# A change to a kernel

A Trainium2 kernel in raw Bass. Each change is traced through the code before it is run; then its result is given, and at the end why.

## The inputs

From the reference program:

~~~python
kernel_name = 'mk_adj_resnorm_d4_adj_r2_0bdf18'
~~~

The reference program's inputs, by name, type and shape:

~~~text
x: float32 [64, 128, 256]
adj: float32 [64, 128, 128]
nodemask: float32 [64, 128]
L0_gnn_W: float32 [256, 512]
L1_gnn_Wv: float32 [256, 256]
L1_gnn_bv: float32 [256]
L1_gnn_aw: float32 [512, 1]
L1_gnn_ab: float32 [1]
L1_gnn_Wk: float32 [3, 256, 256]
L1_gnn_bk: float32 [3, 256]
L2_gnn_Wqk: float32 [256, 512]
L2_gnn_Wv: float32 [256, 256]
L3_gnn_W_qk: float32 [128, 256]
L3_gnn_W_v: float32 [256, 256]
~~~

## The kernel

This version passes the check below. Parts that the changes do not touch are left out, as marked.

~~~python
from contextlib import ExitStack
import concourse.bass as bass
from concourse import mybir
F32 = mybir.dt.float32
F16 = mybir.dt.float16
ALU = mybir.AluOpType
ACT = mybir.ActivationFunctionType
AX_X = mybir.AxisListType.X
P = 128
G = 64
D = 256
C = D // P
ATT = 64
U = 8
QUAD = 4
SCALE = 64.0
PROD = SCALE * SCALE
DEG_EPS = 1e-6
ROW_EPS = 1e-12
LN_EPS = 1e-5
SLOPE = 0.2
N_LOADS = 12
BIAS_STEP = 7
PREP_ACT = 14
PREP_DVE = 28
QUEUE = 2
class Item:
    def __init__(self, index, pos):
        self.index, self.pos = index, pos
    def ring(self, depth):
        return self.pos % depth
    def count(self, back=0):
        return self.index + (1 - back)
class Step:
    def __init__(self, index, pos):
        self.index, self.pos = index, pos
    def item(self, offset):
        if isinstance(self.index, int) and not 0 <= self.index + offset < G:
            return None
        return Item(self.index + offset, (self.pos + offset) % U)
    def at(self, index):
        return isinstance(self.index, int) and self.index == index
def run_steps(eng, lead, lag, body, first=1):
    first = max(first, -(-lag // U))
    last = (G - lead) // U
    for t in range(-lead, first * U):
        body(Step(t, t % U))
    with eng.Fori(first, last) as o:
        for v in range(U):
            body(Step(o * U + v, v))
    for t in range(last * U, G + lag):
        body(Step(t, t % U))
def wait(eng, sem, count):
    if isinstance(count, int) and count <= 0:
        return
    eng.wait_ge(sem, count)
def gnn_stack(nc, x_in, adj_in, mask_in, w0_in, wv1_in, bv1_in, aw1_in, ab1_in, wk1_in, bk1_in,
              wqk2_in, wv2_in, wqk3_in, wv3_in, out):
    with ExitStack() as ctx:
        def sb(name, shape, dt=F32):
            return ctx.enter_context(nc.sbuf_tensor(name, shape, dt))
        def sem(name):
            return ctx.enter_context(nc.semaphore(name))
# ... lines 64 to 67 left out
        deg_m = sb("deg_m", [P, G])
# ... lines 69 to 75 left out
        mask_t = sb("mask_t", [P, G])
        logit_c = sb("logit_c", [P, G])
        logit_d = sb("logit_d", [P, G])
# ... lines 79 to 84 left out
        def staged(words, where=0):
            a = 2 * at_word[where]
            at_word[where] += words
            assert at_word[where] <= G * P
            return stages[where][:, a:a + 2 * words].bitcast(F32)
# ... lines 90 to 105 left out
        def ring_of(layer, shape, dt=F32):
            size = 2 // (1 if dt == F32 else 2)
            for n in shape:
                size *= n
            at = taken[layer]
            taken[layer] += size
            flat = shared[:, at:at + size]
            flat = flat.bitcast(F32) if dt == F32 else flat
            names = "abc"[:len(shape)]
            sizes = dict(zip(names[1:], shape[1:]))
            return flat.rearrange(f"p ({' '.join(names)}) -> p {' '.join(names)}", **sizes)
# ... lines 117 to 134 left out
        alpha = ring_of(1, [2, P])
        asum = sb("asum", [P, 2, 1])
        rsum = sb("rsum", [P, 2, 1])
        rinv = sb("rinv", [P, 2, 1])
        tr = ring_of(1, [2, 2, P], F16)
        tr_t = ring_of(1, [2, 2, P], F16)
        yh = ring_of(1, [2, 2, D], F16)
        zh = ring_of(1, [2, 2, D], F16)
        hr = ring_of(1, [2, D])
        kh = ring_of(2, [2, 2, ATT], F16)
        qs = ring_of(2, [2, ATT])
        dots = sb("dots", [P, 2, QUAD])
        logits = sb("logits", [P, 2, QUAD])
        pmax = sb("pmax", [QUAD, 2, 1])
# ... lines 149 to 161 left out
        bank = [ctx.enter_context(nc.psum_tensor(f"bank{i}", [P, 512], F32)) for i in range(8)]
# ... lines 163 to 171 left out
        prep_dve = sem("prep_dve")
        prep_act = sem("prep_act")
# ... lines 174 to 178 left out
        tr0_done = sem("tr0_done")
        xa_done = sem("xa_done")
        ahi_done = sem("ahi_done")
        alo_done = sem("alo_done")
# ... lines 183 to 185 left out
        coef_done = sem("coef_done")
        hi_done = [None] + [sem(f"hi_done{n}") for n in (1, 2, 3)]
        lo_done = [None] + [sem(f"lo_done{n}") for n in (1, 2, 3)]
        trx_done = [None] + [sem(f"trx_done{n}") for n in (1, 2, 3)]
        xt_done = [None] + [sem(f"xt_done{n}") for n in (1, 2, 3)]
# ... lines 191 to 201 left out
        tt_done = sem("tt_done")
        yhi_done = sem("yhi_done")
        ylo_done = sem("ylo_done")
# ... lines 205 to 208 left out
        relu_done = sem("relu_done")
        qx_done = [None, None, sem("xm_done"), sem("qk_done")]
        ax_done = [None, None, sem("ax_done"), sem("ak_done")]
# ... lines 212 to 214 left out
        dot_done = [None, None, sem("dot_done2"), sem("dot_done3")]
# ... lines 216 to 222 left out
        pback = [None, None, sem("pback2"), sem("pback3")]
        pcol_done = [None, None, sem("pcol_done2"), sem("pcol_done3")]
        v_done = [None, None, sem("v_done2"), sem("v_done3")]
        res_done = [sem(f"res_done{n}") for n in range(4)]
        stats_done = [sem(f"stats_done{n}") for n in range(4)]
        aggr_done = [sem(f"aggr_done{n}") for n in range(4)]
        veps_done = [sem(f"veps_done{n}") for n in range(4)]
        rstd_done = [sem(f"rstd_done{n}") for n in range(4)]
        nb_done = [sem(f"nb_done{n}") for n in range(4)]
        norm_done = [sem(f"norm_done{n}") for n in range(4)]
        xt_last = [None, xwa_done, v_done[2], v_done[3]]
        RES_LAG = [1, 1, 7, 7]
        NORM_LAG = [r + 6 for r in RES_LAG]
        block = ctx.enter_context(nc.Block())
        @block.sync
        def _(sp):
            def load(q, i):
                sp.dma_start(adj[:, bass.ds(q * QUAD, QUAD), :],
                             adj_in[bass.ds(q * QUAD, QUAD)].rearrange("g n m -> n g m"))\
                    .then_inc(a_loaded[i], 16)
                sp.dma_start(x[:, bass.ds(q * QUAD, QUAD), :],
                             x_in[bass.ds(q * QUAD, QUAD)].rearrange("g n d -> n g d"))\
                    .then_inc(x_loaded[i], 16)
            for i in range(QUEUE):
                load(i, i)
            with sp.Fori(1, G // QUAD // QUEUE) as r:
                for i in range(QUEUE):
                    sp.wait_ge(a_loaded[i], 16 * r)
                    sp.wait_ge(x_loaded[i], 16 * r)
                    load(r * QUEUE + i, i)
            with sp.Fori(0, G // 2) as h:
                sp.wait_ge(norm_done[3], 2 * h + 2)
                sp.dma_start(out[bass.ds(h * 2, 2)].rearrange("g n d -> n g d"),
                             x[:, bass.ds(h * 2, 2), :]).then_inc(stored, 16)
            sp.wait_ge(stored, 16 * (G // 2))
        @block.gpsimd
        def _(pool):
            nc.gpsimd.memset(ident[:], 0.0).then_inc(ident_ready, 1)
            nc.gpsimd.memset(ident16[:], 0.0).then_inc(ident_ready, 1)
            pool.wait_ge(ident_ready, 2)
            for m in (ident, ident16):
                nc.gpsimd.affine_select(out=m[:], in_=m[:], compare_op=ALU.not_equal, fill=1.0, base=0,
                                        pattern=[[-1, P]], channel_multiplier=1).then_inc(ident_ready, 1)
            nc.gpsimd.memset(minus_half[:], -0.5).then_inc(pool_ready, 1)
            pool.wait_ge(pool_ready, 1)
            nc.gpsimd.tensor_tensor(rstd[:, 0, :], minus_half[:], minus_half[:], ALU.mult).then_inc(pool_ready, 1)
            pool.wait_ge(pool_ready, 2)
            def inverse_root(n, g):
                if g is None or g.pos % QUAD != QUAD - 1:
                    return
                r = g.ring(8) // QUAD
                wait(pool, veps_done[n], g.count())
                if n and isinstance(g.index, int) and g.index < U:
                    pool.wait_ge(norm_done[n - 1], G)
                wait(pool, norm_done[n], g.count(8))
                nc.gpsimd.tensor_tensor(rstd[:, r, :], veps[:, r, :], minus_half[:], ALU.pow)\
                    .then_inc(rstd_done[n], QUAD)
            def step0(s):
                if g := s.item(3):
                    if g.pos % QUAD == 0:
                        pool.wait_ge(x_loaded[g.pos // QUAD], (g.index - g.pos) * 2 + 16)
                    wait(pool, tr0_done, g.count(2))
                    nc.gpsimd.tensor_copy(x_fixed[:, g.ring(2), :], x[:, g.index, :])\
                        .then_inc(x_fixed_done, 1)
                inverse_root(0, s.item(-RES_LAG[0] - 1))
            run_steps(pool, 3, RES_LAG[0] + 1, step0, first=2)
            for n in (1, 2, 3):
                lead = 4 if n == 1 else 3
                def step(s, n=n, lead=lead):
                    if g := s.item(lead):
                        wait(pool, hi_done[n], g.count())
                        wait(pool, (trx_done if n == 1 else ax_done if n == 2 else trx_done)[n], g.count(4))
                        nc.gpsimd.tensor_tensor(lo[:, g.ring(4), :], x[:, g.index, :], hi[:, g.ring(4), :],
                                                ALU.subtract).then_inc(lo_done[n], 1)
                    inverse_root(n, s.item(-RES_LAG[n] - 1))
                run_steps(pool, lead, RES_LAG[n] + 1, step, first=2)
        @block.scalar
        def _(act):
            act.dma_start(w0_nat, w0_in.rearrange("(c p) f -> p c f", p=P)).then_inc(w0_loaded, 16)
            act.dma_start(mask_nat[0:G, :], mask_in).then_inc(w0_loaded, 16)
            loads = [
                (rows[:, 0:2 * D], aw1_in.rearrange("(a n) -> a n", a=1)),
# ... lines 305 to 317 left out
            act.wait_ge(prep_pe, 1)
            nc.scalar.activation(w0[:, 0, :], bank[0][:], ACT.Copy).then_inc(prep_act, 1)
            nc.scalar.activation(w0[:, 1, :], bank[1][:], ACT.Copy).then_inc(prep_act, 1)
            nc.scalar.activation(mask_t[:], bank[7][:, 0:G], ACT.Copy).then_inc(prep_act, 1)
            act.wait_ge(prep_act, 3)
            def prepare(s):
                if s.at(3):
# ... lines 325 to 348 left out
                if s.at(10):
# ... lines 350 to 352 left out
                    act.wait_ge(prep_act, 11)
                    nc.scalar.activation(w3[0][:], w3_f, ACT.Copy, scale=SCALE).then_inc(prep_act, 1)
                if s.at(11):
                    act.wait_ge(prep_pe, 9)
                    nc.scalar.activation(w2_f[:, :, 0:D], bank[7][:].rearrange("p (c e) -> p c e", c=C),
                                         ACT.Copy).then_inc(prep_act, 1)
                    act.wait_ge(prep_act, 13)
                    nc.scalar.activation(w2[0][:], w2_f, ACT.Copy, scale=SCALE).then_inc(prep_act, 1)
                if s.at(14):
                    act.wait_ge(prep_act, PREP_ACT)
                    act.wait_ge(prep_dve, PREP_DVE)
            def step0(s):
                prepare(s)
                if g := s.item(2):
                    wait(act, tr0_done, g.count())
                    wait(act, ay_done, g.count(4))
                    nc.scalar.activation(xa[:, g.ring(4), :], bank[g.ring(2)][:, 0:D + P], ACT.Copy)\
                        .then_inc(xa_done, 1)
                    nc.scalar.activation(an_t[:, g.index, 0, :], bank[g.ring(2)][:, D:D + P], ACT.Copy)
                    nc.scalar.activation(am_t[:, g.index, 0, :], bank[g.ring(2)][:, D:D + P], ACT.Copy,
                                         scale=mask_t[:, bass.ds(g.index, 1)]).then_inc(ahi_done, 1)
                if g := s.item(0):
                    wait(act, xw0_done, g.count())
                    nc.scalar.activation(y0[:, g.ring(4), :], bank[2 + g.ring(4)][:, D:2 * D], ACT.Copy,
                                         scale=1.0 / SCALE).then_inc(y0_done, 1)
            run_steps(act, 2, 0, step0, first=2)
            def split_hi(n, g):
                wait(act, norm_done[n - 1], g.count())
                wait(act, (trx_done if n != 2 else ax_done)[n], g.count(4))
                if n > 1 and isinstance(g.index, int) and g.index < 4:
                    act.wait_ge((trx_done if n != 3 else ax_done)[n - 1], G)
                nc.scalar.activation(hi[:, g.ring(4), :], x[:, g.index, :], ACT.Copy).then_inc(hi_done[n], 1)
            def save_xt(n, g, last_reader, depth=8):
                wait(act, trx_done[n], g.count())
                wait(act, last_reader[n], g.count(depth))
                if n > 1 and isinstance(g.index, int) and g.index < depth:
                    act.wait_ge(last_reader[n - 1], G)
                nc.scalar.activation(xt[:, g.ring(8), :, :].rearrange("p c n -> p (c n)"),
                                     bank16[g.ring(2)][:, 0:4 * P], ACT.Copy).then_inc(xt_done[n], 1)
            def step1(s):
                if g := s.item(-1):
                    wait(act, tz_done, g.count())
                    wait(act, res_done[1], g.count(2))
                    nc.scalar.activation(hr[:, g.ring(2), :], bank[4 + g.ring(2)][:, 0:D], ACT.Relu,
                                         scale=1.0 / SCALE).then_inc(relu_done, 1)
                if g := s.item(0):
                    wait(act, trt_done, g.count())
                    wait(act, tz_done, g.count(2))
                    nc.scalar.activation(tr_t[:, g.ring(2), :, :].rearrange("p h n -> p (h n)"),
                                         bank16[6 + g.ring(2)][:, 0:2 * P], ACT.Copy).then_inc(tt_done, 1)
                if g := s.item(3):
                    save_xt(1, g, xt_last)
                if g := s.item(4):
                    split_hi(1, g)
                if g := s.item(0):
                    wait(act, ty_done, g.count())
                    nc.scalar.activation(zh[:, g.ring(2), 0, :], bank[4 + g.ring(2)][:, D:2 * D], ACT.Copy,
                                         scale=1.0 / SCALE).then_inc(zhi_done, 1)
                if g := s.item(2):
                    wait(act, u_done, g.count())
                    wait(act, ty_done, g.count(2))
                    nc.scalar.activation(yh[:, g.ring(2), 0, :], bank[2 + g.ring(2)][:, 0:D], ACT.Copy,
                                         scale=1.0 / SCALE).then_inc(yhi_done, 1)
                    wait(act, lk_done, g.count())
                    wait(act, alpha_done, g.count(2))
                    nc.scalar.activation(ex[:, g.ring(2), :], lk[:, g.ring(2), :], ACT.Exp,
                                         scale=1.0 / PROD).then_inc(ex_done, 1)
            run_steps(act, 4, 1, step1)
            def softmax_exp(n, g):
                r = g.ring(8) // QUAD
                wait(act, nmax_done[n], g.count())
                wait(act, pback[n], g.count(8))
                if n == 3 and isinstance(g.index, int) and g.index < U:
                    act.wait_ge(pback[2], G)
                nc.scalar.activation(pexp[:, r, :], bank[7][0:QUAD, 0:P], ACT.Exp, bias=nmax[:, r, :],
                                     accum_out=psums[:, r, :]).then_inc(pexp_done[n], QUAD)
            def step2(s):
                if g := s.item(3):
                    split_hi(2, g)
                if g := s.item(2):
                    save_xt(2, g, xt_last)
                if g := s.item(1):
                    wait(act, qx_done[2], g.count())
                    wait(act, dot_done[2], g.count(2))
                    if isinstance(g.index, int) and g.index < 2:
                        act.wait_ge(res_done[1], G)
                    nc.scalar.activation(hr[:, g.ring(2), :], bank[2 + g.ring(2)][:, 0:D], ACT.Copy)\
                        .then_inc(q_saved[2], 1)
                if (g := s.item(-2)) and g.pos % QUAD == QUAD - 1:
                    softmax_exp(2, g)
            run_steps(act, 3, 2, step2, first=2)
            def step3(s):
                if g := s.item(3):
                    split_hi(3, g)
                if g := s.item(2):
                    save_xt(3, g, xt_last)
                if g := s.item(1):
                    wait(act, qx_done[3], g.count())
                    wait(act, dot_done[3], g.count(2))
                    nc.scalar.activation(qs[:, g.ring(2), :], bank[2 + g.ring(2)][:, 0:ATT], ACT.Copy)\
                        .then_inc(q_saved[3], 1)
                    nc.scalar.activation(kh[:, g.ring(2), 0, :], bank[2 + g.ring(2)][:, ATT:2 * ATT], ACT.Copy,
                                         scale=1.0 / SCALE).then_inc(khi_done, 1)
                if (g := s.item(-2)) and g.pos % QUAD == QUAD - 1:
                    softmax_exp(3, g)
            run_steps(act, 3, 2, step3, first=2)
        @block.vector
        def _(dve):
            v = nc.vector
            v.memset(ones1[:], 1.0).then_inc(prep_dve, 1)
            v.memset(ones_row[:], 1.0).then_inc(prep_dve, 1)
            v.memset(rows[:, 4 * D + 1:4 * D + 2], 0.0).then_inc(prep_dve, 1)
            for w in w1:
                v.memset(w[:, :, 3 * D:3 * D + 2], 0.0).then_inc(prep_dve, 1)
            def prepare(s):
# ... lines 468 to 474 left out
                for c in range(C):
                    if s.at(5 + c):
                        dve.wait_ge(prep_act, 4)
                        v.scalar_tensor_tensor(out=w1[1][:, c, 0:3 * D],
                                               in0=wk_f[:, c].rearrange("p k f -> p (k f)"), scalar=SCALE,
# ... lines 480 to 527 left out
            def norm_stats(n, s):
                if g := s.item(-RES_LAG[n]):
                    dve.wait_ge(prep_dve, 1)
                    wait(dve, res_done[n], g.count())
                    v.bn_stats(bst[:, g.ring(8), :], x[:, g.index, :]).then_inc(stats_done[n], 1)
# ... lines 533 to 557 left out
            def norm_tail(n, s):
                norm_aggr(n, s)
                norm_stats(n, s)
                norm_apply(n, s)
            def step0(s):
# ... lines 563 to 569 left out
                if (g := s.item(4)) and g.pos % QUAD == 0:
# ... lines 571 to 577 left out
                    wait(dve, degm_done, g.count(1 - QUAD))
                    v.reciprocal(rdeg[:, r, :], deg_m[:, cols]).then_inc(rdeg_done, QUAD)
                if g := s.item(3):
                    r, k = g.pos // QUAD, g.pos % QUAD
                    wait(dve, rdeg_done, g.count(k + 1 - QUAD))
                    wait(dve, tr0_done, g.count(4))
                    v.tensor_scalar(an[:, g.ring(4), :], adj[:, g.index, :], rdeg[:, r, k:k + 1], SCALE,
                                    ALU.mult, ALU.mult).then_inc(an_done, 1)
                if g := s.item(2):
                    wait(dve, ahi_done, g.count())
                    a_t = bank[g.ring(2)][:, D:D + P]
                    v.tensor_tensor(an_t[:, g.index, 1, :], a_t, an_t[:, g.index, 0, :], ALU.subtract)
                    v.scalar_tensor_tensor(out=am_t[:, g.index, 1, :], in0=a_t,
                                           scalar=mask_t[:, bass.ds(g.index, 1)], in1=am_t[:, g.index, 0, :],
                                           op0=ALU.mult, op1=ALU.subtract).then_inc(alo_done, 1)
            run_steps(dve, 4, NORM_LAG[0], step0, first=2)
            def step1(s):
                if s.pos == 0 and (g := s.item(-2)):
                    wait(dve, res_done[1], g.count())
                norm_apply(1, s)
                norm_aggr(1, s)
                if g := s.item(1):
                    r = g.ring(2)
                    wait(dve, ex_done, g.count())
                    v.scalar_tensor_tensor(out=alpha[:, r, :], in0=adj[:, g.index, :], scalar=1.0,
                                           in1=ex[:, r, :], op0=ALU.mult, op1=ALU.mult,
                                           accum_out=asum[:, r, :]).then_inc(alpha_done, 1)
                    wait(dve, yhi_done, g.count())
                    v.scalar_tensor_tensor(out=yh[:, r, 1, :], in0=bank[2 + r][:, 0:D], scalar=1.0 / SCALE,
                                           in1=yh[:, r, 0, :], op0=ALU.mult, op1=ALU.subtract)\
                        .then_inc(ylo_done, 1)
                    wait(dve, alpha_done, g.count())
                    v.tensor_scalar(rsum[:, r, :], asum[:, r, :], ROW_EPS, 1.0 / SCALE, ALU.add, ALU.mult)\
                        .then_inc(rsum_done, 1)
                if g := s.item(-1):
                    wait(dve, relu_done, g.count())
                    v.tensor_tensor(x[:, g.index, :], x[:, g.index, :], hr[:, g.ring(2), :], ALU.add)\
                        .then_inc(res_done[1], 1)
                if g := s.item(1):
                    r = g.ring(2)
                    wait(dve, rsum_done, g.count())
                    v.reciprocal(rinv[:, r, :], rsum[:, r, :]).then_inc(rinv_done, 1)
                    wait(dve, rinv_done, g.count())
                    v.tensor_scalar(tr[:, r, 0, :], alpha[:, r, :], rinv[:, r, :], None, ALU.mult)\
                        .then_inc(thi_done, 1)
                if g := s.item(2):
                    xwb = bank[2 + g.ring(2)]
                    wait(dve, xwb_done, g.count())
                    v.tensor_scalar(u[:, g.ring(2), :], xwb[:, D + 2:D + 2 + P], xwb[:, D:D + 1],
                                    score_c[:, 0:1], ALU.add, ALU.add).then_inc(u_done, 1)
                if g := s.item(1):
                    r = g.ring(2)
                    wait(dve, thi_done, g.count())
                    v.scalar_tensor_tensor(out=tr[:, r, 1, :], in0=alpha[:, r, :], scalar=rinv[:, r, :],
                                           in1=tr[:, r, 0, :], op0=ALU.mult, op1=ALU.subtract)\
                        .then_inc(tlo_done, 1)
                if g := s.item(2):
                    wait(dve, u_done, g.count())
                    v.scalar_tensor_tensor(out=lk[:, g.ring(2), :], in0=u[:, g.ring(2), :], scalar=SLOPE,
                                           in1=u[:, g.ring(2), :], op0=ALU.mult, op1=ALU.max)\
                        .then_inc(lk_done, 1)
                if g := s.item(0):
                    wait(dve, zhi_done, g.count())
                    v.scalar_tensor_tensor(out=zh[:, g.ring(2), 1, :], in0=bank[4 + g.ring(2)][:, D:2 * D],
                                           scalar=1.0 / SCALE, in1=zh[:, g.ring(2), 0, :],
                                           op0=ALU.mult, op1=ALU.subtract).then_inc(zlo_done, 1)
                norm_stats(1, s)
            run_steps(dve, 2, NORM_LAG[1], step1)
            v.tensor_scalar(logit_d[:], deg_m[:], 1.0 / (8 * PROD * PROD), None, ALU.mult)\
                .then_inc(coef_done, 1)
            v.scalar_tensor_tensor(out=logit_c[:], in0=deg_m[:], scalar=1.0 / (16 * PROD * PROD),
                                   in1=mask_t[:], op0=ALU.mult, op1=ALU.mult).then_inc(coef_done, 1)
            dve.wait_ge(coef_done, 2)
            def gate_steps(n, width, s):
                quad2 = (g := s.item(-2)) and g.pos % QUAD == QUAD - 1 and g
                quad3 = (g := s.item(-3)) and g.pos % QUAD == QUAD - 1 and g
                quad4 = (g := s.item(-4)) and g.pos % QUAD == QUAD - 1 and g
                if n == 3 and (g := s.item(0)):
                    wait(dve, khi_done, g.count())
                    v.scalar_tensor_tensor(out=kh[:, g.ring(2), 1, :], in0=bank[2 + g.ring(2)][:, ATT:2 * ATT],
                                           scalar=1.0 / SCALE, in1=kh[:, g.ring(2), 0, :],
                                           op0=ALU.mult, op1=ALU.subtract).then_inc(klo_done, 1)
                if g := quad4:
                    wait(dve, pback[n], g.count())
                    v.tensor_copy(pcol[:, g.ring(8) // QUAD, :], bank[7][:, P:P + QUAD])\
                        .then_inc(pcol_done[n], QUAD)
                if g := quad3:
                    r = g.ring(8) // QUAD
                    wait(dve, pexp_done[n], g.count())
                    v.reciprocal(pinv[:, r, :], psums[:, r, :]).then_inc(pinv_done[n], QUAD)
                if g := quad2:
                    wait(dve, turned[n], g.count())
                    v.tensor_reduce(pmax[:, g.ring(8) // QUAD, :], bank[7][0:QUAD, 0:P], AX_X, ALU.max)\
                        .then_inc(pmax_done[n], QUAD)
                norm_apply(n, s)
                if g := quad3:
                    r = g.ring(8) // QUAD
                    wait(dve, pinv_done[n], g.count())
                    v.tensor_scalar(prow[:, r, :], pexp[:, r, :], pinv[:, r, :], 1.0 / SCALE,
                                    ALU.mult, ALU.mult).then_inc(prow_done[n], QUAD)
                if g := quad2:
                    r = g.ring(8) // QUAD
                    wait(dve, pmax_done[n], g.count())
                    v.tensor_scalar(nmax[:, r, :], pmax[:, r, :], -1.0, None, ALU.mult)\
                        .then_inc(nmax_done[n], QUAD)
                if g := s.item(-RES_LAG[n]):
                    r, k = g.ring(8) // QUAD, g.ring(QUAD)
                    wait(dve, v_done[n], g.count())
                    wait(dve, pcol_done[n], g.count(k + 1 - QUAD))
                    v.scalar_tensor_tensor(out=x[:, g.index, :], in0=bank[4 + g.ring(2)][:, 0:D],
                                           scalar=pcol[:, r, k:k + 1], in1=x[:, g.index, :],
                                           op0=ALU.mult, op1=ALU.add).then_inc(res_done[n], 1)
                if s.pos == 0 and (g := s.item(-RES_LAG[n] - 1)):
                    wait(dve, res_done[n], g.count())
                if g := s.item(0):
                    r, k = g.ring(8) // QUAD, g.ring(QUAD)
                    wait(dve, ax_done[n], g.count())
                    wait(dve, q_saved[n], g.count())
                    v.scalar_tensor_tensor(out=junk[:, g.ring(2), 0:width],
                                           in0=bank[2 + g.ring(2)][:, D:D + width], scalar=1.0,
                                           in1=(hr if n == 2 else qs)[:, g.ring(2), :],
                                           op0=ALU.mult, op1=ALU.mult, accum_out=dots[:, r, k:k + 1])\
                        .then_inc(dot_done[n], 1)
                norm_aggr(n, s)
                norm_stats(n, s)
                if (g := s.item(0)) and g.pos % QUAD == QUAD - 1:
                    r = g.ring(8) // QUAD
                    wait(dve, dot_done[n], g.count())
                    v.tensor_tensor(logits[:, r, :], dots[:, r, :],
                                    (logit_c if n == 2 else logit_d)[:, bass.ds(g.index - (QUAD - 1), QUAD)],
                                    ALU.mult).then_inc(logit_done[n], QUAD)
            run_steps(dve, 0, NORM_LAG[2], lambda s: gate_steps(2, D, s))
            run_steps(dve, 0, NORM_LAG[3], lambda s: gate_steps(3, ATT, s))
        @block.tensor
        def _(pe):
            pe.wait_ge(ident_ready, 4)
            pe.wait_ge(w0_loaded, 32)
            for c in range(C):
                for half in range(2):
# ... lines 717 to 720 left out
            nc.tensor.transpose(bank[7][:, 0:G], mask_nat[0:G, :], ident[0:G, 0:G]).then_inc(prep_pe, 1)
            pe.wait_ge(prep_act, 3)
            def prepare(s):
                if s.at(3):
# ... lines 725 to 732 left out
                if s.at(5):
                    pe.wait_ge(prep_act, 5)
                    nc.tensor.matmul(bank[6][:, 0:2], ones_row[:], rows[:, 4 * D:4 * D + 2], start=True,
                                     stop=True).then_inc(prep_pe, 1)
# ... lines 737 to 769 left out
            def split_product(dst, left, right, first, last=True):
                for n, (a, b) in enumerate(((0, 0), (0, 1), (1, 0))):
                    m = nc.tensor.matmul(dst, left(a), right(b), start=first and n == 0, stop=last and n == 2,
                                         skip_group_check=True)
                return m
            def step0(s):
                if g := s.item(2):
                    wait(pe, x_fixed_done, g.count())
                    wait(pe, an_done, g.count())
                    wait(pe, alo_done, g.count(2))
                    b = bank[g.ring(2)]
                    for c in range(C):
                        nc.tensor.transpose(b[:, c * P:(c + 1) * P], x_fixed[:, g.ring(2), c * P:(c + 1) * P],
                                            ident[:])
                    nc.tensor.transpose(b[:, D:D + P], an[:, g.ring(4), :], ident[:]).then_inc(tr0_done, 1)
                if g := s.item(1):
                    wait(pe, xa_done, g.count())
                    wait(pe, res_done[0], g.count(4))
                    for c in range(C):
                        m = nc.tensor.matmul(bank[2 + g.ring(4)][:], xa[:, g.ring(4), c * P:(c + 1) * P],
                                             w0[:, c, :], start=(c == 0), stop=False, skip_group_check=True)
                    m.then_inc(xw0_done, 1)
                if g := s.item(0):
                    wait(pe, y0_done, g.count())
                    nc.tensor.matmul(bank[2 + g.ring(4)][:, 0:D], xa[:, g.ring(4), D:D + P], y0[:, g.ring(4), :],
                                     start=False, stop=True, skip_group_check=True).then_inc(ay_done, 1)
                prepare(s)
            run_steps(pe, 2, 0, step0, first=2)
            pe.wait_ge(prep_act, PREP_ACT)
            pe.wait_ge(prep_dve, PREP_DVE)
            def turn_x(n, g):
                wait(pe, lo_done[n], g.count())
                wait(pe, xt_done[n], g.count(2))
                for h, part in enumerate((hi, lo)):
                    for c in range(C):
                        at = (2 * h + c) * P
                        t = nc.tensor.transpose(bank16[g.ring(2)][:, at:at + P],
                                                part[:, g.ring(4), c * P:(c + 1) * P], ident16[:])
                t.then_inc(trx_done[n], 1)
            def times_x(dst, g, w, a, b, first):
                for c in range(C):
                    m = split_product(dst, lambda h: xt[:, g.ring(8), 2 * h + c, :],
                                      lambda h: w[h][:, c, a:b], first and c == 0, c == C - 1)
                return m
            def step1(s):
                if g := s.item(0):
                    wait(pe, tlo_done, g.count())
                    wait(pe, tt_done, g.count(2))
                    for h in range(2):
                        t = nc.tensor.transpose(bank16[6 + g.ring(2)][:, h * P:(h + 1) * P],
                                                tr[:, g.ring(2), h, :], ident16[:])
                    t.then_inc(trt_done, 1)
                if g := s.item(3):
                    turn_x(1, g)
                if g := s.item(2):
                    b = bank[2 + g.ring(2)]
                    wait(pe, xt_done[1], g.count())
                    wait(pe, ylo_done, g.count(2))
                    times_x(b[:, 0:D + 2], g, w1, 2 * D, 3 * D + 2, True)
                    for c in range(C):
                        m = split_product(b[:, D + 2:D + 2 + P], lambda h: vj[h][:, c, :],
                                          lambda h: xt[:, g.ring(8), 2 * h + c, :], False, c == C - 1)
                    m.then_inc(xwb_done, 1)
                if g := s.item(0):
                    wait(pe, tt_done, g.count())
                    wait(pe, ylo_done, g.count())
                    split_product(bank[4 + g.ring(2)][:, D:2 * D], lambda h: tr_t[:, g.ring(2), h, :],
                                  lambda h: yh[:, g.ring(2), h, :], False).then_inc(ty_done, 1)
                if g := s.item(1):
                    b = bank[4 + g.ring(2)]
                    wait(pe, relu_done, g.count(2))
                    times_x(b[:], g, w1, 0, 2 * D, True)
                    nc.tensor.matmul(b[:, 0:D], ones1[:], bias1[:], start=False, stop=False,
                                     skip_group_check=True).then_inc(xwa_done, 1)
                if g := s.item(0):
                    wait(pe, zlo_done, g.count())
                    split_product(bank[4 + g.ring(2)][:, 0:D], lambda h: tr_t[:, g.ring(2), h, :],
                                  lambda h: zh[:, g.ring(2), h, :], False).then_inc(tz_done, 1)
            pe.wait_ge(alo_done, G)
            pe.wait_ge(res_done[0], G)
            run_steps(pe, 3, 0, step1)
            def gate_steps(n, s):
                if g := s.item(1 - RES_LAG[n]):
                    wait(pe, res_done[n], g.count(2))
                    a = D if n == 2 else P
                    times_x(bank[4 + g.ring(2)][:, 0:D], g, w2 if n == 2 else w3, a, a + D, True)\
                        .then_inc(v_done[n], 1)
                if g := s.item(0):
                    b = bank[2 + g.ring(2)]
                    if n == 2:
                        wait(pe, q_saved[n], g.count())
                        split_product(b[:, D:2 * D], lambda h: am_t[:, g.index, h, :],
                                      lambda h: (hi, lo)[h][:, g.ring(4), :], False).then_inc(ax_done[2], 1)
                    else:
                        wait(pe, klo_done, g.count())
                        split_product(b[:, D:D + ATT], lambda h: an_t[:, g.index, h, :],
                                      lambda h: kh[:, g.ring(2), h, :], False).then_inc(ax_done[3], 1)
                if g := s.item(2):
                    turn_x(n, g)
                if g := s.item(1):
                    wait(pe, xt_done[n], g.count())
                    wait(pe, dot_done[n], g.count(2))
                    width = D if n == 2 else 2 * ATT
                    times_x(bank[2 + g.ring(2)][:, 0:width], g, w2 if n == 2 else w3, 0, width, True)\
                        .then_inc(qx_done[n], 1)
                if (g := s.item(-1)) and g.pos % QUAD == QUAD - 1:
                    wait(pe, logit_done[n], g.count())
                    wait(pe, pcol_done[n], g.count(4))
                    nc.tensor.matmul(bank[7][0:QUAD, 0:P], logits[:, g.ring(8) // QUAD, :], ident[:],
                                     start=True, stop=True).then_inc(turned[n], QUAD)
                if (g := s.item(-3)) and g.pos % QUAD == QUAD - 1:
                    wait(pe, prow_done[n], g.count())
                    nc.tensor.matmul(bank[7][:, P:P + QUAD], prow[:, g.ring(8) // QUAD, :],
                                     ident[0:QUAD, 0:QUAD], start=True, stop=True).then_inc(pback[n], QUAD)
            pe.wait_ge(xt_done[1], G)
            pe.wait_ge(ylo_done, G)
            pe.wait_ge(relu_done, G)
            pe.wait_ge(tt_done, G)
            run_steps(pe, 2, RES_LAG[2] - 1, lambda s: gate_steps(2, s))
            pe.wait_ge(xt_done[2], G)
            pe.wait_ge(dot_done[2], G)
            pe.wait_ge(res_done[2], G)
            pe.wait_ge(pcol_done[2], G)
            run_steps(pe, 2, RES_LAG[3] - 1, lambda s: gate_steps(3, s))
_INPUTS = ["x", "adj", "nodemask", "L0_gnn_W", "L1_gnn_Wv", "L1_gnn_bv", "L1_gnn_aw", "L1_gnn_ab",
           "L1_gnn_Wk", "L1_gnn_bk", "L2_gnn_Wqk", "L2_gnn_Wv", "L3_gnn_W_qk", "L3_gnn_W_v"]
def kernel(**inputs):
    import numpy as np
    import concourse.bacc as bacc
    from concourse.bass_utils import run_bass_kernel_spmd
    nc = bacc.Bacc("TRN2", target_bir_lowering=False, num_devices=1)
    arrays, args = {}, []
    for name in _INPUTS:
        a = np.ascontiguousarray(inputs[name])
        if name == "L1_gnn_aw":
            a = a.reshape(-1)
        arrays[f"in_{name}"] = a
        args.append(nc.dram_tensor(f"in_{name}", a.shape, mybir.dt.from_np(a.dtype), kind="ExternalInput").ap())
    out = nc.dram_tensor("out_x", (G, P, D), F32, kind="ExternalOutput").ap()
    gnn_stack(nc, *args, out)
    result = run_bass_kernel_spmd(nc, [arrays], core_ids=[0])
    return result.results[0]["out_x"]
~~~

## The check

Each version is built for the chip and then run in the instruction-level simulator with its race detector on. The run must end, and the outputs must be finite and agree with the reference within bounds. A version can fail by a data race, a semaphore race, a deadlock, NaN or inf, wrong values, a read of memory that it has not written, or a refusal by the build. The simulator fills memory that was never written with NaN and refuses most reads of bytes that still belong to an earlier tile.

## Change 1, to the kernel above

~~~diff
--- before.py
+++ after.py
@@ -40,20 +40,30 @@
         return Item(self.index + offset, (self.pos + offset) % U)
     def at(self, index):
         return isinstance(self.index, int) and self.index == index
-def run_steps(eng, lead, lag, body, first=1):
-    first = max(first, -(-lag // U))
-    last = (G - lead) // U
-    for t in range(-lead, first * U):
-        body(Step(t, t % U))
-    with eng.Fori(first, last) as o:
-        for v in range(U):
-            body(Step(o * U + v, v))
-    for t in range(last * U, G + lag):
-        body(Step(t, t % U))
+def run_layers(eng, layers):
+    before, before_lag = None, 0
+    for n, (lead, lag, body, peel) in enumerate(layers):
+        first = max(peel, -(-max(lag, before_lag) // U))
+        for t in range(-lead, first * U):
+            if before and t < before_lag:
+                before(Step(G + t, t % U))
+            body(Step(t, t % U))
+        with eng.Fori(first, G // U - 1) as o:
+            for v in range(U):
+                body(Step(o * U + v, v))
+        next_lead = layers[n + 1][0] if n + 1 < len(layers) else -lag
+        for t in range(G - U, G - next_lead):
+            body(Step(t, t % U))
+        before, before_lag = body, lag
 def wait(eng, sem, count):
     if isinstance(count, int) and count <= 0:
         return
     eng.wait_ge(sem, count)
+def wait_slot(eng, reader, g, depth, reader_before=None):
+    if not isinstance(g.index, int) or g.index >= depth:
+        eng.wait_ge(reader, g.count(depth))
+    elif reader_before is not None:
+        eng.wait_ge(reader_before, G + g.count(depth))
 def gnn_stack(nc, x_in, adj_in, mask_in, w0_in, wv1_in, bv1_in, aw1_in, ab1_in, wk1_in, bk1_in,
               wqk2_in, wv2_in, wqk3_in, wv3_in, out):
     with ExitStack() as ctx:
@@ -138,8 +148,8 @@
         rinv = sb("rinv", [P, 2, 1])
         tr = ring_of(1, [2, 2, P], F16)
         tr_t = ring_of(1, [2, 2, P], F16)
+        zh = ring_of(1, [2, 2, D], F16)
         yh = ring_of(1, [2, 2, D], F16)
-        zh = ring_of(1, [2, 2, D], F16)
         hr = ring_of(1, [2, D])
         kh = ring_of(2, [2, 2, ATT], F16)
         qs = ring_of(2, [2, ATT])
@@ -230,6 +240,7 @@
         rstd_done = [sem(f"rstd_done{n}") for n in range(4)]
         nb_done = [sem(f"nb_done{n}") for n in range(4)]
         norm_done = [sem(f"norm_done{n}") for n in range(4)]
+        hi_last = [None, trx_done[1], ax_done[2], trx_done[3]]
         xt_last = [None, xwa_done, v_done[2], v_done[3]]
         RES_LAG = [1, 1, 7, 7]
         NORM_LAG = [r + 6 for r in RES_LAG]
@@ -272,9 +283,7 @@
                     return
                 r = g.ring(8) // QUAD
                 wait(pool, veps_done[n], g.count())
-                if n and isinstance(g.index, int) and g.index < U:
-                    pool.wait_ge(norm_done[n - 1], G)
-                wait(pool, norm_done[n], g.count(8))
+                wait_slot(pool, norm_done[n], g, 8, norm_done[n - 1] if n else None)
                 nc.gpsimd.tensor_tensor(rstd[:, r, :], veps[:, r, :], minus_half[:], ALU.pow)\
                     .then_inc(rstd_done[n], QUAD)
             def step0(s):
@@ -285,17 +294,16 @@
                     nc.gpsimd.tensor_copy(x_fixed[:, g.ring(2), :], x[:, g.index, :])\
                         .then_inc(x_fixed_done, 1)
                 inverse_root(0, s.item(-RES_LAG[0] - 1))
-            run_steps(pool, 3, RES_LAG[0] + 1, step0, first=2)
-            for n in (1, 2, 3):
-                lead = 4 if n == 1 else 3
-                def step(s, n=n, lead=lead):
+            def later_step(n, lead):
+                def step(s):
                     if g := s.item(lead):
                         wait(pool, hi_done[n], g.count())
-                        wait(pool, (trx_done if n == 1 else ax_done if n == 2 else trx_done)[n], g.count(4))
                         nc.gpsimd.tensor_tensor(lo[:, g.ring(4), :], x[:, g.index, :], hi[:, g.ring(4), :],
                                                 ALU.subtract).then_inc(lo_done[n], 1)
                     inverse_root(n, s.item(-RES_LAG[n] - 1))
-                run_steps(pool, lead, RES_LAG[n] + 1, step, first=2)
+                return step
+            run_layers(pool, [(3, RES_LAG[0] + 1, step0, 2), (4, RES_LAG[1] + 1, later_step(1, 4), 2),
+                              (3, RES_LAG[2] + 1, later_step(2, 3), 2), (3, RES_LAG[3] + 1, later_step(3, 3), 2)])
         @block.scalar
         def _(act):
             act.dma_start(w0_nat, w0_in.rearrange("(c p) f -> p c f", p=P)).then_inc(w0_loaded, 16)
@@ -375,18 +383,15 @@
                     wait(act, xw0_done, g.count())
                     nc.scalar.activation(y0[:, g.ring(4), :], bank[2 + g.ring(4)][:, D:2 * D], ACT.Copy,
                                          scale=1.0 / SCALE).then_inc(y0_done, 1)
-            run_steps(act, 2, 0, step0, first=2)
             def split_hi(n, g):
                 wait(act, norm_done[n - 1], g.count())
-                wait(act, (trx_done if n != 2 else ax_done)[n], g.count(4))
-                if n > 1 and isinstance(g.index, int) and g.index < 4:
-                    act.wait_ge((trx_done if n != 3 else ax_done)[n - 1], G)
+                if n == 1 and isinstance(g.index, int) and g.index < 4:
+                    act.wait_ge(tr0_done, G - 1 + g.index // 2)
+                wait_slot(act, hi_last[n], g, 4, hi_last[n - 1])
                 nc.scalar.activation(hi[:, g.ring(4), :], x[:, g.index, :], ACT.Copy).then_inc(hi_done[n], 1)
             def save_xt(n, g, last_reader, depth=8):
                 wait(act, trx_done[n], g.count())
-                wait(act, last_reader[n], g.count(depth))
-                if n > 1 and isinstance(g.index, int) and g.index < depth:
-                    act.wait_ge(last_reader[n - 1], G)
+                wait_slot(act, last_reader[n], g, depth, last_reader[n - 1])
                 nc.scalar.activation(xt[:, g.ring(8), :, :].rearrange("p c n -> p (c n)"),
                                      bank16[g.ring(2)][:, 0:4 * P], ACT.Copy).then_inc(xt_done[n], 1)
             def step1(s):
@@ -417,13 +422,10 @@
                     wait(act, alpha_done, g.count(2))
                     nc.scalar.activation(ex[:, g.ring(2), :], lk[:, g.ring(2), :], ACT.Exp,
                                          scale=1.0 / PROD).then_inc(ex_done, 1)
-            run_steps(act, 4, 1, step1)
             def softmax_exp(n, g):
                 r = g.ring(8) // QUAD
                 wait(act, nmax_done[n], g.count())
-                wait(act, pback[n], g.count(8))
-                if n == 3 and isinstance(g.index, int) and g.index < U:
-                    act.wait_ge(pback[2], G)
+                wait_slot(act, pback[n], g, 8, pback[n - 1])
                 nc.scalar.activation(pexp[:, r, :], bank[7][0:QUAD, 0:P], ACT.Exp, bias=nmax[:, r, :],
                                      accum_out=psums[:, r, :]).then_inc(pexp_done[n], QUAD)
             def step2(s):
@@ -433,14 +435,11 @@
                     save_xt(2, g, xt_last)
                 if g := s.item(1):
                     wait(act, qx_done[2], g.count())
-                    wait(act, dot_done[2], g.count(2))
-                    if isinstance(g.index, int) and g.index < 2:
-                        act.wait_ge(res_done[1], G)
+                    wait_slot(act, dot_done[2], g, 2, res_done[1])
                     nc.scalar.activation(hr[:, g.ring(2), :], bank[2 + g.ring(2)][:, 0:D], ACT.Copy)\
                         .then_inc(q_saved[2], 1)
                 if (g := s.item(-2)) and g.pos % QUAD == QUAD - 1:
                     softmax_exp(2, g)
-            run_steps(act, 3, 2, step2, first=2)
             def step3(s):
                 if g := s.item(3):
                     split_hi(3, g)
@@ -455,7 +454,7 @@
                                          scale=1.0 / SCALE).then_inc(khi_done, 1)
                 if (g := s.item(-2)) and g.pos % QUAD == QUAD - 1:
                     softmax_exp(3, g)
-            run_steps(act, 3, 2, step3, first=2)
+            run_layers(act, [(2, 0, step0, 2), (4, 1, step1, 1), (3, 2, step2, 2), (3, 2, step3, 2)])
         @block.vector
         def _(dve):
             v = nc.vector
@@ -590,7 +589,6 @@
                     v.scalar_tensor_tensor(out=am_t[:, g.index, 1, :], in0=a_t,
                                            scalar=mask_t[:, bass.ds(g.index, 1)], in1=am_t[:, g.index, 0, :],
                                            op0=ALU.mult, op1=ALU.subtract).then_inc(alo_done, 1)
-            run_steps(dve, 4, NORM_LAG[0], step0, first=2)
             def step1(s):
                 if s.pos == 0 and (g := s.item(-2)):
                     wait(dve, res_done[1], g.count())
@@ -642,12 +640,12 @@
                                            scalar=1.0 / SCALE, in1=zh[:, g.ring(2), 0, :],
                                            op0=ALU.mult, op1=ALU.subtract).then_inc(zlo_done, 1)
                 norm_stats(1, s)
-            run_steps(dve, 2, NORM_LAG[1], step1)
-            v.tensor_scalar(logit_d[:], deg_m[:], 1.0 / (8 * PROD * PROD), None, ALU.mult)\
-                .then_inc(coef_done, 1)
-            v.scalar_tensor_tensor(out=logit_c[:], in0=deg_m[:], scalar=1.0 / (16 * PROD * PROD),
-                                   in1=mask_t[:], op0=ALU.mult, op1=ALU.mult).then_inc(coef_done, 1)
-            dve.wait_ge(coef_done, 2)
+                if s.at(8):
+                    v.tensor_scalar(logit_d[:], deg_m[:], 1.0 / (8 * PROD * PROD), None, ALU.mult)\
+                        .then_inc(coef_done, 1)
+                    v.scalar_tensor_tensor(out=logit_c[:], in0=deg_m[:], scalar=1.0 / (16 * PROD * PROD),
+                                           in1=mask_t[:], op0=ALU.mult, op1=ALU.mult).then_inc(coef_done, 1)
+                    dve.wait_ge(coef_done, 2)
             def gate_steps(n, width, s):
                 quad2 = (g := s.item(-2)) and g.pos % QUAD == QUAD - 1 and g
                 quad3 = (g := s.item(-3)) and g.pos % QUAD == QUAD - 1 and g
@@ -706,8 +704,9 @@
                     v.tensor_tensor(logits[:, r, :], dots[:, r, :],
                                     (logit_c if n == 2 else logit_d)[:, bass.ds(g.index - (QUAD - 1), QUAD)],
                                     ALU.mult).then_inc(logit_done[n], QUAD)
-            run_steps(dve, 0, NORM_LAG[2], lambda s: gate_steps(2, D, s))
-            run_steps(dve, 0, NORM_LAG[3], lambda s: gate_steps(3, ATT, s))
+            run_layers(dve, [(4, NORM_LAG[0], step0, 2), (2, NORM_LAG[1], step1, 1),
+                             (0, NORM_LAG[2], lambda s: gate_steps(2, D, s), 1),
+                             (0, NORM_LAG[3], lambda s: gate_steps(3, ATT, s), 1)])
         @block.tensor
         def _(pe):
             pe.wait_ge(ident_ready, 4)
@@ -794,12 +793,9 @@
                     nc.tensor.matmul(bank[2 + g.ring(4)][:, 0:D], xa[:, g.ring(4), D:D + P], y0[:, g.ring(4), :],
                                      start=False, stop=True, skip_group_check=True).then_inc(ay_done, 1)
                 prepare(s)
-            run_steps(pe, 2, 0, step0, first=2)
-            pe.wait_ge(prep_act, PREP_ACT)
-            pe.wait_ge(prep_dve, PREP_DVE)
             def turn_x(n, g):
                 wait(pe, lo_done[n], g.count())
-                wait(pe, xt_done[n], g.count(2))
+                wait_slot(pe, xt_done[n], g, 2, alo_done if n == 1 else xt_done[n - 1])
                 for h, part in enumerate((hi, lo)):
                     for c in range(C):
                         at = (2 * h + c) * P
@@ -819,11 +815,16 @@
                         t = nc.tensor.transpose(bank16[6 + g.ring(2)][:, h * P:(h + 1) * P],
                                                 tr[:, g.ring(2), h, :], ident16[:])
                     t.then_inc(trt_done, 1)
+                if s.at(-3):
+                    pe.wait_ge(prep_act, PREP_ACT)
+                    pe.wait_ge(prep_dve, PREP_DVE)
                 if g := s.item(3):
                     turn_x(1, g)
                 if g := s.item(2):
                     b = bank[2 + g.ring(2)]
                     wait(pe, xt_done[1], g.count())
+                    if s.at(-2) or s.at(-1):
+                        pe.wait_ge(res_done[0], G - 3 + g.index)
                     wait(pe, ylo_done, g.count(2))
                     times_x(b[:, 0:D + 2], g, w1, 2 * D, 3 * D + 2, True)
                     for c in range(C):
@@ -837,7 +838,7 @@
                                   lambda h: yh[:, g.ring(2), h, :], False).then_inc(ty_done, 1)
                 if g := s.item(1):
                     b = bank[4 + g.ring(2)]
-                    wait(pe, relu_done, g.count(2))
+                    wait_slot(pe, relu_done, g, 2, res_done[0])
                     times_x(b[:], g, w1, 0, 2 * D, True)
                     nc.tensor.matmul(b[:, 0:D], ones1[:], bias1[:], start=False, stop=False,
                                      skip_group_check=True).then_inc(xwa_done, 1)
@@ -845,12 +846,9 @@
                     wait(pe, zlo_done, g.count())
                     split_product(bank[4 + g.ring(2)][:, 0:D], lambda h: tr_t[:, g.ring(2), h, :],
                                   lambda h: zh[:, g.ring(2), h, :], False).then_inc(tz_done, 1)
-            pe.wait_ge(alo_done, G)
-            pe.wait_ge(res_done[0], G)
-            run_steps(pe, 3, 0, step1)
             def gate_steps(n, s):
                 if g := s.item(1 - RES_LAG[n]):
-                    wait(pe, res_done[n], g.count(2))
+                    wait_slot(pe, res_done[n], g, 2, relu_done if n == 2 else res_done[n - 1])
                     a = D if n == 2 else P
                     times_x(bank[4 + g.ring(2)][:, 0:D], g, w2 if n == 2 else w3, a, a + D, True)\
                         .then_inc(v_done[n], 1)
@@ -868,29 +866,22 @@
                     turn_x(n, g)
                 if g := s.item(1):
                     wait(pe, xt_done[n], g.count())
-                    wait(pe, dot_done[n], g.count(2))
+                    wait_slot(pe, dot_done[n], g, 2, ylo_done if n == 2 else dot_done[n - 1])
                     width = D if n == 2 else 2 * ATT
                     times_x(bank[2 + g.ring(2)][:, 0:width], g, w2 if n == 2 else w3, 0, width, True)\
                         .then_inc(qx_done[n], 1)
                 if (g := s.item(-1)) and g.pos % QUAD == QUAD - 1:
                     wait(pe, logit_done[n], g.count())
-                    wait(pe, pcol_done[n], g.count(4))
+                    wait_slot(pe, pcol_done[n], g, 4, tt_done if n == 2 else pcol_done[n - 1])
                     nc.tensor.matmul(bank[7][0:QUAD, 0:P], logits[:, g.ring(8) // QUAD, :], ident[:],
                                      start=True, stop=True).then_inc(turned[n], QUAD)
                 if (g := s.item(-3)) and g.pos % QUAD == QUAD - 1:
                     wait(pe, prow_done[n], g.count())
                     nc.tensor.matmul(bank[7][:, P:P + QUAD], prow[:, g.ring(8) // QUAD, :],
                                      ident[0:QUAD, 0:QUAD], start=True, stop=True).then_inc(pback[n], QUAD)
-            pe.wait_ge(xt_done[1], G)
-            pe.wait_ge(ylo_done, G)
-            pe.wait_ge(relu_done, G)
-            pe.wait_ge(tt_done, G)
-            run_steps(pe, 2, RES_LAG[2] - 1, lambda s: gate_steps(2, s))
-            pe.wait_ge(xt_done[2], G)
-            pe.wait_ge(dot_done[2], G)
-            pe.wait_ge(res_done[2], G)
-            pe.wait_ge(pcol_done[2], G)
-            run_steps(pe, 2, RES_LAG[3] - 1, lambda s: gate_steps(3, s))
+            run_layers(pe, [(2, 0, step0, 2), (3, 0, step1, 1),
+                            (2, RES_LAG[2] - 1, lambda s: gate_steps(2, s), 1),
+                            (2, RES_LAG[3] - 1, lambda s: gate_steps(3, s), 1)])
 _INPUTS = ["x", "adj", "nodemask", "L0_gnn_W", "L1_gnn_Wv", "L1_gnn_bv", "L1_gnn_aw", "L1_gnn_ab",
            "L1_gnn_Wk", "L1_gnn_bk", "L2_gnn_Wqk", "L2_gnn_Wv", "L3_gnn_W_qk", "L3_gnn_W_v"]
 def kernel(**inputs):
~~~

### Trace

1. Diff in order.
- `run_steps` becomes `run_layers`: the tail of layer n (steps G to G+lag) is interleaved with the head of layer n+1; `wait_slot` is added.
- `zh` and `yh` swap places in `shared` (equal sizes).
- `hi_last` list is added.
- Pool: `inverse_root` uses `wait_slot`; the `lo` write loses its own slot wait.
- ACT: the slot waits of `hi`, `xt`, `hr`, `pexp` become `wait_slot`; `split_hi` gains a `tr0_done` wait.
- DVE: the coefficients move into `step1` at step 8.
- PE: barriers between layers go; `wait_slot` covers banks 0-7.

2. Does `run_layers` cover every step once? Take PE, (2,0),(3,0),(2,6),(2,6). Layer 0: t = -2..15, loop 2..6 (steps 16..55), then range(56, 64-3) = 56..60. Layer 1: t = -3..7, `before_lag` = 0, so `before` is never called at t >= 0. At t = -3, -2, -1, `t < before_lag` holds and `before(Step(61..63))` runs. Steps 0-63 are complete. Layer 2: range(56, 62), then t = -2, -1 run steps 62, 63. In layer 3, t = -2..5 run steps 62..69 of layer 2, which is G+lag = 70. The last layer has next_lead = -6, so range(56, 70). `pos` is t % U, and G % U = 0, so it agrees. Coverage is exact.

3. Does the loop reach an item out of range? The body loop ends at step 55; lead 4 gives item 59. `first` is max(peel, ceil(max(lag, before_lag)/U)); for DVE layer 2, lag 13 gives 2, so symbolic steps start at 16 and 16-13 = 3. Layer 1 on DVE: NORM_LAG 7 and before_lag 7 give first 1; step 8-7 = 1. In range. Layer 3: before_lag 13 gives t up to 15. Fine.

4. `wait_slot` counts: g.count(depth) = index+1-depth. Index 0 depth 8: G-7, so the earlier layer's item 57 is done, which holds slot 1 (57 % 8 = 1). Is that one item off? count(back) = index + 1 - back; for slot 0 the earlier holder is item 56, count 57 = G-7. Count 57 means items 0..56 done. Exact. At index = depth: count 1, item 0. Exact. For a symbolic index the first branch runs; first loop step >= 8, so counts are positive: step 8 with item offset -6 in gate layers starts at 16 or at least 8-6 = 2 with depth 2, count 1. `v_done` item is 1-7 = -6: PE layer 2 has lag 6, first = 1, index 2, count 1. Good.

5. Semaphore increments in QUADs: `inverse_root` at index 3: norm_done[n-1] >= G-4 = 60; half r = 0 was last used by items 56..59, reader norm_apply. Right. `pback[n-1]` at index 3, depth 8: 60, met by the increment for quad ending 59. For n = 2, pback[1] is None; `wait_slot` skips None, and index 3 < 8. Good. `pcol_done[n]` depth 4, index 3: `tt_done` >= G+0 = 64 or pcol_done[2] >= 64.

6. Layer 0 to 1 in PE. What do banks 0-7 hold? Layer 0: bank 0,1 (tr0), 2-5 (xw0). Prepare uses 6 and 7. Layer 1 turn_x writes bank16[ring 2], taken as views of banks 0,1 (the definition is among left-out lines; `bank16[6 + ...]` indexes the same way). Item 0 at t = -3: `alo_done` >= G-1 = 63: item 62 used bank 0. Exact, and alo follows ACT's three reads through `ahi_done`. The PE's tr0 of items 62, 63 came at steps 60, 61. At t = -3, `before` runs step 61 first, tr0 of item 63. Good. Item 1: alo_done >= 64.

7. Layer 1 xwb uses bank 2 + ring(2): item 0 at t = -2. Layer 0 items 60 (bank 2), 61, 62, 63 occupy 2..5. Guard `s.at(-2)`: g.index = 0, res_done[0] >= 61: item 60 in bank 2 read. Item 1: 62, item 61. Bank 4 is item 62: xwa item 0 waits `wait_slot(relu_done, g, 2, res_done[0])` = G-1 = 63. Exact; item 1: 64. y0's ACT read of those banks precedes ay and res. The residual reader of layer 0 is in the unseen lines, under res_done[0].

8. Deadlock across engines? PE at t = -3 waits alo_done 63, from DVE layer 0 step 60; turn_x also waits lo_done[1] >= 1, from Pool after hi_done, after norm_done[0] >= 1. But within `turn_x` at t = -3 `before(61)` already ran: xw0 62, ay 61. PE then needs hi item 0: ACT runs split_hi at its t = -4, where the new `tr0_done` >= 63 is item 62, tr0 at PE step 60. Met. Item 1: also 63; items 2, 3: 64, tr0 of 63 at PE step 61, which is before PE's t = -3. ACT t = -4 runs before(60), i.e. xa 62 and y0 60; t = -3 before(61): xa 63, y0 61 needs xw0 61 from PE step 60. t = -1 before(63): y0 63 needs xw0 63, from PE step 62 at t = -2, which follows PE's turn_x item 0 and its wait on lo item 0. At t = -2 before(62): y0 62 needs xw0 62, PE step 61, done ahead of turn_x. ACT at t = -3 saves xt at item(3) = 0: needs trx 1 from PE t = -3, Pool lo 1, ACT hi item 0 at t = -4. Closed. PE t = -2: before(62): ay 62 needs y0 62 by ACT t = -2's `before`; fine. turn_x 1 needs hi 1 at ACT t = -3, after save_xt 0? item(3) at t = -3 is 0; met. xwb 0 then res_done[0] >= 61, by DVE.

9. DVE layer 0 to 1: (4,7), (2,7). Layer 0 ends range(56, 62); layer 1 t = -2.. runs before(62..70). Step 1 t = -1: u item 1, lk, and item(1) = 0 needs ex 0 from ACT t = -2, needing u 0, lk 0 from DVE t = -2, xwb 0 from PE t = -2 needing res_done[0] 61. DVE t = -2 runs before(62) first, whose residual is item 61 at lag 1. xwb 1 at PE t = -1 needs 62; met. xwa 0 needs 63, DVE before(63) gives item 62 at t = -1; DVE t = -1 then waits ex_done 1 and yhi: available without xwa. u 1 at t = -1 needs xwb 1 from PE t = -1. PE order there: turn_x 2, xwb 1, before xwa at item(1) = 0. Good. xwa 1 at t = 0 needs 64, DVE t = 0 before(64) comes first. Closed.

10. `hi` ring, layer 0 to 1: why `tr0_done`? `hi`/`lo` may alias layer-0 storage (declarations left out); `lo` losing its wait relies on `hi_done`, after `hi_last` >= count. trx and ax read both hi and lo at once, so the hi slot wait carries over to lo. Index 0-3 in layer 1: hi_last[0] is None, the tr0 wait stands in: 63 for items 0,1, 64 for 2,3, consistent with `x_fixed` ring 2 holding items 62 and 63. Hi occupying one storage and lo the other under that guard cannot be told from the printed lines.

11. `shared`: layer 1 and layer 2 rings alias (`taken[layer]`), maybe layer 0 too. kh, qs belong to layer list 2 but are written in layer 3 steps; xt and xa? Layer 1 rings at offset: those before alpha are left out. With barriers gone, layer-1 rings (ex, lk, u, alpha) are written at t = -2 while layer-0 tail (xa, y0) for items 62, 63 is live. The zh/yh swap is deliberate: yh is written early (t = -2), zh at t = 0, so zh moves to lower addresses. Which layer-0 buffer zh or yh overlays: an and xa/y0 are likely, but lines 117-134 are left out. yh item 0 is written at ACT t = -2 after u_done, hence after res_done[0] >= 61 and xwb 0. Items 62, 63 of layer-0 rings remain in slots 2 and 3 of 4. Unseen, so not guessed.

12. kh and qs in layer 3 over layer 1 rings: separated by layer 2 entire; first write at ACT step t = 0-1, after qx_done[3], which follows all layer 1 work through PE order. Layer 2's `junk` location is unseen. hr at layer 2 item 0: res_done[1] >= G-1, slot 0 last held 62. Exact.

13. PE layer 1 to 2: turn_x item 0 waits xt_done[1] 63, bank 0. qx item 0 waits ylo_done 63: bank 2 item 62, whose readers are u, yhi, ylo; ylo waits yhi. At t = -1. v item 0 waits relu_done 63: bank 4's columns D:2D (zhi/zlo) are read before tz, before relu. Bank 7 turned waits tt_done 64, bank16[7]; ring 1 of 63. Layer 2's ax item 0 reads hi/lo; am_t is older. `times_x` with w2 is prepared. PE order in `gate_steps`: none cycles: hi 2 of item 0 needs norm_done[1] 1, long past, and trx_done[1] >= G-3 = 61, PE step 57.

14. Layer 2 to 3: `ax_done[3]` at hi; hi_last[2] = ax_done[2] >= 61, PE step 60. ACT layer 3 t = -3 does before(61) then split_hi(3, 0): needs norm_done[2] >= 1 and ax 61. PE t = -2 runs before(62) first. ACT before(62) q_saved 63 at t = -2, PE ax 62, fine. ACT t = -1: split_hi item 2 needs ax_done[2] >= 63: PE ax 62 at PE t = -2. split_hi item 3 at t = 0 needs ax 64: PE before(63) at t = -1. Of hi, PE t = -2 turn_x(3, 0) needs item 0 only. Closed. PE turned at t = -1+... before(64): quad ending 63. Then layer 3 turned at t = 4 needs pcol_done[2] >= 64: DVE quad4 at step 67, i.e. t = 3; PE pback at step 66, t = 2. Good. ACT softmax step 65, t = 1: PE t = 0 before. ACT lag is 2, t < 2. Good. But bank 7: tensors pcol read by DVE precedes turned. pmax/pexp reads precede it too.

15. qx 3 item 0 at PE t = -1 waits dot_done[2] >= 63; DVE step 62 gives it. DVE has lead 0, so layer 2 step 63 ends the range, then t = 0 runs before(64). qx item 1 at t = 0: 64, done. `qs` in ACT waits dot_done[3] plain; first items follow qx. v: layer 3 item 0 at t = 6 waits res_done[2] 63; res item 62 at DVE step 69, t = 5. DVE t = 5's own step waits ax_done[3] 6, PE t = 5. PE t = 5 before(69) v item 63 waits res_done[2] 62, DVE t = 4. Closed. Layer 3 v item 1 at PE t = 7 needs 64: DVE t = 6 before(70). Good.

16. DVE same-engine ordering: dots, logits, pcol, prow slots in layer 3 versus layer 2. prow half 0 written at t = 6: pback[2] of 59 long past. pexp half 0: pback[2] 60. pmax, nmax: nmax half read by ACT exp; quad ending 3 at t = 5, earlier reader at t <= 1, and DVE has already waited on pexp_done[2] through quad3. dots: logits half 0 overwritten at t = 3, PE's turned[2] for quad ending 59 done at step 60; DVE waited turned. pcol half 0 is written at t = 7 by layer 3 quad4; its layer-2 readers, items 56..59, ran at steps 63..66. `bst`, mv, veps rings of 8: layer 3 norm_stats item 0 at t = 7; layer 2's aggr for item 56 is at least 7 steps earlier. The Pool reader of veps is behind rstd/norm_apply; norm_aggr is unseen. `junk` ring 2: step t = 0 rewrites junk slot 0, written at step 62; both are DVE writes, and DVE waited for `dot_done[2]` at 64 in step 63; q reuse is as before.

17. Semantics of `if s.pos == 0 and item(-2)` in step1: res_done[1] wait. At t = 0, item(-2) is None; at before(64), item 62: res 63. Fine. Coefficients at `s.at(8)`: first = 1 for layer 1, t ends at 7, since range(-2, 8). Step 8 is in the Fori, whose index is symbolic, so `s.at(8)` is false there. Does any other call give 8? `before(Step(G+t))` gives 62..70. With DVE layer 1: lag NORM_LAG[1] = 7, before_lag NORM_LAG[0] = 7; ceil(7/8) = 1; peel 1. So first = 1 and step 8 never has an int index. `logit_d`, `logit_c` would never be written.

18. Check the lag: RES_LAG = [1, 1, 7, 7], NORM_LAG = [7, 7, 13, 13]; layers `(2, NORM_LAG[1], step1, 1)`. `range(-lead, first * U)` = -2..7. Confirmed. `isinstance(o * U + v, int)` is false, because `at` relies on a loop register; `o` is one, otherwise `eng.Fori` would not be a loop. For step 8 o * U + 0 is an expression.

19. Consequence: layer 2's logits at DVE step 3 read `logit_c[:, 0:4]`, which no printed line has written. That is an SBUF tensor of its own (`sb("logit_c", ...)`), filled with NaN in the simulator. A later `logits` multiply of dots by NaN follows, or the simulator reports the read itself as uninitialised. Left-out lines could write it only if prepared elsewhere, yet the diff moves the only write.

20. Weighing: every wait traced closes, with `shared` overlaps unseen. The missing coefficient write is certain on every schedule. It surfaces at the first `logits` multiply: the read is of never-written memory, ahead of any NaN reaching an output. The forecast is a read of never-written memory; NaN on the way is the close alternative, and a race in the overlapped rings a remoter one.

Verdict before the run: it reads memory that it has not written, or goes out of bounds (chance of passing: 4 in 100).

### Result

The version read memory that it had not written, or went out of bounds.

~~~text
RuntimeError: Attempt to read data for sbuf tensor logit_c (id: 23) accessed memory that's uninitialized
~~~

## Trying a fix

Steps 17 and 18 found it: `logit_c` in the message is the tensor whose only printed write sits under `s.at(8)`, a step inside DVE's `Fori`. The write needs a peeled step; 7 is the last one before the loop and follows layer 0's whole tail.

~~~diff
--- before.py
+++ after.py
@@ -641,5 +641,5 @@
                                            op0=ALU.mult, op1=ALU.subtract).then_inc(zlo_done, 1)
                 norm_stats(1, s)
-                if s.at(8):
+                if s.at(7):
                     v.tensor_scalar(logit_d[:], deg_m[:], 1.0 / (8 * PROD * PROD), None, ALU.mult)\
                         .then_inc(coef_done, 1)
~~~

DVE's `range(-2, 8)` reaches 7 with a Python integer, so both coefficient writes are emitted once and `coef_done` reaches 2 before layer 2. `deg_m` is ready: the reciprocal at step 56 waited for `degm_done` at 64. `mask_t` was already read through ACT's ordering. No slot count or space changes. The remaining risk is a race in `shared` between layers, likely settled by the left-out declarations, or a late wait that the first fault hid. Chance of passing: 82 in 100.

The patched version passed the check.

The run confirms that the write was the only fault the check met, and it accepts the slot waits and `shared` overlaps on its schedules; the patched version was not run on a chip. The patch cures the fault and keeps the layer overlap whole. It adds no wait. That the declarations settle `shared` was a guess at left-out lines. The other printed `s.at` tests name peeled steps.

## Why change 1 failed

`Step.at` holds only for a Python integer, and inside `Fori` the kernel passes `Step(o * U + v, v)`, whose index is none. A block under `s.at` is therefore emitted only for a number among the peeled steps; the rule is in the kernel's own lines. Before the change both writes and `dve.wait_ge(coef_done, 2)` stood outside any step, between two `run_steps` calls. A chip would be harmed too: by the code, the logits would be scaled by whatever bytes lay there (not run).

The trace in hindsight. The forecast was right, by the real cause. Steps 17 and 18 decided it, and step 19 found the reader.

Step 1 is false in "`wait_slot` covers banks 0-7": bank 6 has none; its transposes keep the plain `tt_done` wait. Its "steps G to G+lag" is false too: the overlapped tail runs from step G less the next layer's lead to G+lag-1, as step 2 counts it. Step 4 first says count 57 means "item 57 is done"; it means items 0 to 56, as the same step then states. Step 17's "62..70" is the range of the first layer's tail; `step1` gets 64 to 70 there, because the third layer's lead on the vector engine is 0, and 8 is absent either way. Step 11 puts the first write of `alpha` at t = -2; it is at t = -1, where `s.item(1)` is item 0. Step 14's "`ax_done[3]` at hi" is false: `hi_last[3]` is `trx_done[3]`, and the first four items wait on `ax_done[2]`.

Step 16's "at least 7 steps earlier" for the aggregation rested on left-out `norm_aggr`; steps 10 and 11 left `hi`/`lo` storage and the `shared` overlaps open. The patched version differs only in the step number, so the simulator accepts those overlaps and the slot waits; for the chip that settles nothing.

To carry over. When one-time work moves into a loop body behind a test on an integer step, list the integer steps that the peeled ranges actually produce and check that the tested number is among them exactly once, after its operands are written and before the first reader.
